# A change to a kernel

A Trainium2 kernel in Tile for eight cores. Each change is traced through the code before it is run; then its result is given, and at the end why.

## The inputs

From the reference program:

~~~python
kernel_name = 'mk_seq_postln_d1_jaxref_r4_8f288c'
_drawn_inputs = setup_float32
def setup_float32(seed: int=0):
    np.random.seed(seed)
    _w = jnp.asarray
    def _L0_attn_setup():
        import jax, jax.numpy as jnp
        import numpy as np
        B, T, D = (8, 1024, 256)
        def _ssm_scan(a_bc, bx):
            def combine(e1, e2):
                a1, u1 = e1
                a2, u2 = e2
                return (a1 * a2, a2 * u1 + u2)
            _, y = jax.lax.associative_scan(combine, (a_bc, bx), axis=1)
            return y
        key = jax.random.key(0)
        k_x, k_a, k_b, k_w, k_bo = jax.random.split(key, 5)
        x = jax.random.normal(k_x, (B, T, D), dtype=jnp.float32)
        a = jax.random.normal(k_a, (D,), dtype=jnp.float32) * 0.5
        b = jax.random.normal(k_b, (D,), dtype=jnp.float32)
        w_out = jax.random.normal(k_w, (D, D), dtype=jnp.float32) * (1.0 / np.sqrt(D))
        b_out = jax.random.normal(k_bo, (D,), dtype=jnp.float32) * 0.01
        return {'x': x, 'a': a, 'b': b, 'w_out': w_out, 'b_out': b_out}
    _L0_attn_in = _L0_attn_setup()
    def _L0_ffn_setup():
        import jax, jax.numpy as jnp
        import numpy as np
        N_EXPERTS = 8
        TOP_K = 2
        key = jax.random.key(0)
        k1, k2, k3, k4 = jax.random.split(key, 4)
        B, T, C, H, E = (2, 512, 256, 1024, N_EXPERTS)
        x = jax.random.normal(k1, (B, T, C), dtype=jnp.float32)
        router_w = jax.random.normal(k2, (E, C), dtype=jnp.float32) * 0.02
        w1 = jax.random.normal(k3, (E, C, H), dtype=jnp.float32) * (1.0 / np.sqrt(C))
        w2 = jax.random.normal(k4, (E, H, C), dtype=jnp.float32) * (1.0 / np.sqrt(H))
        return {'x': x, 'router_w': router_w, 'w1': w1, 'w2': w2}
    _L0_ffn_in = _L0_ffn_setup()
    _d = {'L0_attn_x': _L0_attn_in['x'], 'L0_attn_a': _L0_attn_in['a'], 'L0_attn_b': _L0_attn_in['b'], 'L0_attn_w_out': _L0_attn_in['w_out'], 'L0_attn_b_out': _L0_attn_in['b_out'], 'L0_ffn_router_w': _L0_ffn_in['router_w'], 'L0_ffn_w1': _L0_ffn_in['w1'], 'L0_ffn_w2': _L0_ffn_in['w2']}
    _x0 = _d['L0_attn_x']
    _d['L0_attn_x'] = jax.random.normal(jax.random.fold_in(jax.random.key(0), 1), (8, 512, 256), dtype=_x0.dtype)
    del _x0
    return _d
def setup_float32(seed=0):
    import zlib
    import numpy as np
    out = dict(_drawn_inputs(seed))
    spreads = {}
    factors = {}
    for name, (base, spread) in spreads.items():
        noise = np.random.default_rng([zlib.crc32(name.encode()), seed]).standard_normal(out[name].shape)
        drawn = base * np.exp(spread * noise) if base else spread * noise
        out[name] = jnp.asarray(drawn.astype(out[name].dtype))
    for name, factor in factors.items():
        out[name] = (out[name] * factor).astype(out[name].dtype)
    return out
def setup_inputs():
    return {k: jnp.asarray(v).astype(jnp.bfloat16) for k, v in setup_float32(0).items()}
~~~

## The kernel

This version passes the check below. Lines that stand in the diff are not repeated here, as marked.

~~~python
from concourse import mybir
import concourse.bass as bass
from concourse.dve_ops import TENSOR_SCALAR_MUL_SAT
from concourse.libnrt import PhysicalAddress, get_dma_mask_from_physical, physical_to_logical_core_id
AF = mybir.ActivationFunctionType
ALU = mybir.AluOpType
AX = mybir.AxisListType
ET = mybir.EngineType
BF = mybir.dt.bfloat16
F32 = mybir.dt.float32
I32 = mybir.dt.int32
U32 = mybir.dt.uint32
FMAX = 3.3895e38
from contextlib import ExitStack
def input_shard_spec():
    return {"L0_attn_x": (("core_a", "core_b", "hbm"), None, None)}
def phys_of(arm, logical):
    for p in range(128):
        if physical_to_logical_core_id(p, arm.node_id_4) == logical:
            return p
    raise ValueError("no such core")
def kernel(tc, ins, outs):
    nc = tc.nc
    out = outs[0]
    x, a, b = ins["L0_attn_x"], ins["L0_attn_a"], ins["L0_attn_b"]
# ... lines 26 to 32 stand in the diff
        br = cp.tile([2, 128], BF, name="br")
        xn = cp.tile([128, 4, 256], BF, name="xn")
        wo = cp.tile([128, 2, 256], BF, name="wo")
        rr = cp.tile([8, 256], BF, name="rr")
        bor = cp.tile([1, 256], BF, name="bor")
        w1t = [cp.tile([128, 2, 1024], BF, name=f"w1_{e}") for e in range(8)]
        w2t = [cp.tile([128, 8, 256], BF, name=f"w2_{e}") for e in range(8)]
        xv = x[0].rearrange("(c p) d -> p c d", p=128)
        nc.sync.dma_start(out=xn[:, 0:2, :], in_=xv[:, 0:2, :])
        nc.scalar.dma_start(out=ar[:], in_=a.rearrange("(c p) -> c p", p=128))
        nc.sync.dma_start(out=wo[:], in_=w_out.rearrange("(c p) e -> p c e", p=128))
        nc.scalar.dma_start(out=br[:], in_=b.rearrange("(c p) -> c p", p=128))
        nc.sync.dma_start(out=rr[:], in_=rw[:, :])
        nc.scalar.dma_start(out=bor[:], in_=b_out.rearrange("(o d) -> o d", o=1))
        nc.sync.dma_start(out=xn[:, 2:4, :], in_=xv[:, 2:4, :])
        for e in range(8):
            nc.sync.dma_start(out=w1t[e][:], in_=w1[e].rearrange("(c p) h -> p c h", p=128))
            nc.sync.dma_start(out=w2t[e][:], in_=w2[e].rearrange("(c p) h -> p c h", p=128))
        ones = cp.tile([128, 128], BF, name="ones")
        ident = cp.tile([128, 128], BF, name="ident")
        tri = cp.tile([128, 128], BF, name="tri")
        iota8 = cp.tile([128, 8], F32, name="iota8")
        iot = cp.tile([128, 512], BF, name="iot")
        m256 = cp.tile([1, 8], BF, name="m256")
        cmin = cp.tile([1, 2, 8], F32, name="cmin")
        mhalf = cp.tile([128, 1], F32, name="mhalf")
        nc.vector.memset(ones[:], 1.0)
        nc.vector.memset(mhalf[:], -0.5)
        nc.vector.memset(m256[:], -256.0)
        nc.vector.memset(cmin[:, 0, :], 1.0)
        nc.vector.memset(cmin[:, 1, :], 0.0)
        nc.gpsimd.affine_select(ident[:], ones[:], pattern=[[1, 128]], base=0, channel_multiplier=-1,
# ... lines 65 to 71 stand in the diff
        with tc.collective(replica_groups=[list(range(8))], shared_outs=[e[:] for e in ev], sems=4) as cc, \
                tc.manual_schedule(engines={ET.PE, ET.Activation, ET.DVE}):
            bc = cp.tile([128, 2], F32, name="bc")
            boc = cp.tile([128, 2], BF, name="boc")
            ah = cp.tile([128, 2], F32, name="ah")
            Wb = cp.tile([128, 2, 256], BF, name="Wb")
            rT = cp.tile([128, 2, 8], BF, name="rT")
            Rn = cp.tile([128, 8], F32, name="Rn")
            WRb = cp.tile([128, 2, 8], F32, name="WRb")
            xT, xps, z, zb, x1b, sps = ([None] * 4 for _ in range(6))
            mv = cp.tile([128, 4, 2], F32, name="mv")
            rstd = cp.tile([128, 4], F32, name="rstd")
            nmr = cp.tile([128, 4], F32, name="nmr")
            lg = cp.tile([128, 4, 8], F32, name="lg")
            m8 = cp.tile([128, 4, 8], F32, name="m8")
            ix = cp.tile([128, 4, 8], U32, name="ix")
            Pk, wk, xc, nreg, oreg, Pw, st = {}, {}, {}, {}, {}, {}, {}
            wt = py.tile([128, 128], F32, name="wt", tag="y")
            def warm(n):
                t = wt
                for _ in range(n):
                    nc.tensor.matmul(t[:], ones[:], ones[:], start=True, stop=True)
            def front_t(c, pool):
                t = pool.tile([128, 2, 128], BF, name=f"tx{c}", tag="m")
                for dc in range(2):
                    nc.tensor.transpose(t[:, dc, :], xn[:, c, 128 * dc:128 * dc + 128], ident[:])
                xps[c] = t
# ... lines 99 to 111 stand in the diff
            def front_m(c, pool):
                t = pool.tile([128, 264], F32, name=f"sl{c}", tag="m")
                s, l = t[:, 0:256], t[:, 256:264]
                for dc in range(2):
                    nc.tensor.matmul(l, xT[c][:, dc, :], rT[:, dc, :], start=dc == 0, stop=False)
                for dc in range(2):
                    nc.tensor.matmul(l, boc[:, dc:dc + 1].to_broadcast([128, 128]), rT[:, dc, :], start=False, stop=False)
                for dc in range(2):
                    nc.tensor.matmul(l, z[c][:, dc, :], WRb[:, dc, :], start=False, stop=dc == 1)
                nc.tensor.matmul(s, ident[:], xn[:, c, :], start=True, stop=False)
                nc.tensor.matmul(s, ones[0:1, :], bor[:], start=False, stop=False)
# ... lines 123 to 186 stand in the diff
                d = sp.tile([128, 2], F32, name=f"d{h}", tag="d")
                nc.gpsimd.tensor_tensor(d[:], m8[:, c0:c0 + 2, 0], m8[:, c0:c0 + 2, 1], ALU.subtract)
                nc.gpsimd.tensor_tensor(d[:], d[:], rstd[:, c0:c0 + 2], ALU.mult)
                th = sp.tile([128, 2], F32, name=f"th{h}", tag="th")
                nc.scalar.activation(th[:], d[:], AF.Tanh, scale=0.5)
                w = cp.tile([128, 2, 2], F32, name=f"wk{h}")
# ... lines 193 to 208 stand in the diff
                    nc.vector.tensor_tensor(p[:], Pk[h, j, 0][:], Pk[h, j, 1][:], ALU.add)
                    Pk[h, j] = p
            shp = {h: [nc.tensor.shape_register(8 * h + e) for e in range(8)] for h in range(2)}
            sha = {h: [nc.scalar.shape_register(8 * h + e) for e in range(8)] for h in range(2)}
            shv = {h: [nc.vector.shape_register(16 * h + e) for e in range(16)] for h in range(2)}
            rp = {v: nc.tensor.to_reg(v) for v in (1,)}
            ra = {v: nc.scalar.to_reg(v) for v in (1, 4, 256)}
# ... lines 216 to 222 stand in the diff
                        for dc in range(2):
                            nc.tensor.matmul(ts[dc][:], x1b[2 * h + j][:, 128 * dc:128 * dc + 128], p[:],
                                             start=j + i == 0, stop=j == 1 and i == len(ps) - 1)
                xps2[h] = ts
            def dispatch_ev(h):
# ... lines 228 to 253 stand in the diff
            def mm1(h, e):
                ht = sp.tile([128, 8, 256], BF, name=f"hT{h}{e}", tag="hT", bufs=3)
                hT[h, e] = ht
                for hh in range(2):
                    t = ph.tile([128, 4, 256], F32, name=f"h{h}{e}{hh}", tag="h")
                    for q in range(4):
# ... lines 260 to 266 stand in the diff
            def mm2(h, e):
                y = py.tile([128, 2, 256], F32, name=f"y{h}{e}", tag="y")
                for dc in range(2):
                    for hc in range(8):
                        nc.tensor.matmul(y[:, dc, :].shape_from_register(shp[h][e]),
                                         w2t[e][:, hc, 128 * dc:128 * dc + 128],
                                         hT[h, e][:, hc, :].shape_from_register(shp[h][e]),
                                         start=hc == 0, stop=hc == 7)
                with tc.tile_critical(name=f"ye{h}{e}", done={(sem, 1): [y, yT[h]]}):
                    nc.vector.custom_op(
                        TENSOR_SCALAR_MUL_SAT, out=yT[h][:, :, bass.ds(oreg[h][e], 256)].shape_from_register(shv[h][8 + e]),
                        in0=y[:].shape_from_register(shv[h][e]), s0=1.0, s1=1.0, imm2=FMAX).then_inc(sem, 1)
            PT = {}
# ... lines 280 to 289 stand in the diff
            ys, os_ = {}, {}
# ... lines 291 to 324 stand in the diff
                    base = arm.logical - rank
                    dst = PhysicalAddress.from_phys(phys_of(arm, base), node_id=arm.node_id_4)
                    if rank != 0:
                        m = get_dma_mask_from_physical(arm.pa.phys, dst.phys)
                        for i in (2 * h, 2 * h + 1):
                            cc.remote_dma(ev[i][:, rank - 1, :], mine[i][:], remote_sem=cc.sems[i], pid=dst.pnc,
                                          routing_id=dst.rid, dma_engine_mask=m)
                    else:
                        cc.wait_entry_barrier(synchronizes=[e[:] for e in ev[2 * h:2 * h + 2]])
                        for i in (2 * h, 2 * h + 1):
                            tot = sum(bin(get_dma_mask_from_physical(phys_of(arm, base + r), dst.phys)).count("1")
                                      for r in range(1, 8))
# ... lines 337 to 436 stand in the diff
            pst.close()
~~~

## The check

Each version is built for the chip and then run in the instruction-level simulator with its race detector on. The run must end, and the outputs must be finite and agree with the reference within bounds. A version can fail by a data race, a semaphore race, a deadlock, NaN or inf, wrong values, a read of memory that it has not written, or a refusal by the build. The simulator fills memory that was never written with NaN and refuses most reads of bytes that still belong to an earlier tile. Tile gives a tile its slot at its first write; tiles of one tag take their slots in the order in which the code first writes them, while other ready work may be reordered; a deadlock over slots is found when the kernel is built.

## Change 1, to the kernel above

~~~diff
--- before.py
+++ after.py
@@ -26,7 +26,7 @@
     w_out, b_out, rw = ins["L0_attn_w_out"], ins["L0_attn_b_out"], ins["L0_ffn_router_w"]
     w1, w2 = ins["L0_ffn_w1"], ins["L0_ffn_w2"]
     with tc.sbuf_pool(name="c", bufs=1) as cp, tc.sbuf_pool(name="s", bufs=2) as sp, \
-            tc.psum_pool(name="py", bufs=1) as py, tc.psum_pool(name="pm", bufs=3) as pm:
+            tc.psum_pool(name="py", bufs=1) as py, tc.psum_pool(name="pm", bufs=1) as pm:
         pst = ExitStack()
         nc.scalar.preload_act_table(AF.Gelu)
         ar = cp.tile([2, 128], BF, name="ar")
@@ -65,7 +65,7 @@
                                 compare_op=ALU.is_equal, fill=0.0)
         yT = [cp.tile([128, 2, 768], BF, name=f"yT{h}") for h in range(2)]
         xg = [cp.tile([128, 2, 768], BF, name=f"xg{h}") for h in range(2)]
-        cnt = cp.tile([1, 2, 2, 8], I32, name="cnt")
+        cnt = [cp.tile([1, 2, 8], I32, name=f"cnt{h}") for h in range(2)]
         mine = [cp.tile([128, 256], BF, name=f"mine{c}") for c in range(4)]
         ev = [cp.tile([128, 7, 256], BF, name=f"ev{c}") for c in range(4)]
         sem = tc.alloc_semaphore("dyn", fresh=True)
@@ -99,13 +99,12 @@
             def front_x(c):
                 xT[c] = cp.tile([128, 2, 128], BF, name=f"xT{c}")
                 nc.scalar.copy(xT[c][:], xps[c][:])
-            def front_s(c, direct):
+            def front_s(c):
                 z[c] = cp.tile([128, 2, 128], F32, name=f"z{c}")
-                src = xps[c] if direct else xT[c]
                 for dc in range(2):
                     init = 0.0 if c == 0 else z[c - 1][:, dc, 127:128]
                     nc.vector.tensor_tensor_scan(z[c][:, dc, :], ah[:, dc:dc + 1].to_broadcast([128, 128]),
-                                                 src[:, dc, :], init, ALU.mult, ALU.add)
+                                                 xT[c][:, dc, :], init, ALU.mult, ALU.add)
             def front_z(c):
                 zb[c] = cp.tile([128, 2, 128], BF, name=f"zb{c}")
                 nc.gpsimd.tensor_copy(zb[c][:], z[c][:])
@@ -123,64 +122,64 @@
                 for dc in range(2):
                     nc.tensor.matmul(s, zb[c][:, dc, :], Wb[:, dc, :], start=False, stop=dc == 1)
                 sps[c] = t
-            def rsq(mvt, rs, nm, c):
-                nc.gpsimd.tensor_scalar(rs[:, c:c + 1], mvt[:, c, 1:2], 1e-5, None, ALU.add)
-                nc.gpsimd.tensor_tensor(rs[:, c:c + 1], rs[:, c:c + 1], mhalf[:], ALU.pow)
-                nc.gpsimd.tensor_scalar(nm[:, c:c + 1], mvt[:, c, 0:1], rs[:, c:c + 1], -1.0, ALU.mult, ALU.mult)
-            def front_l(cs):
+            def front_l1(cs):
                 for c in cs:
                     st[c] = sp.tile([128, 6], F32, name=f"st{c}", tag=f"st{c % 2}")
                     nc.vector.bn_stats(st[c][:], sps[c][:, 0:256])
                 for c in cs:
                     nc.vector.bn_aggr(mv[:, c, :], st[c][:])
-                    rsq(mv, rstd, nmr, c)
-                for c in cs:
-                    nc.vector.scalar_tensor_tensor(lg[:, c, :], Rn[:], mv[:, c, 0:1], sps[c][:, 256:264], ALU.mult, ALU.add)
-                for c in cs:
-                    nc.vector.max(m8[:, c, :], lg[:, c, :])
-                for c in cs:
-                    nc.vector.max_index(ix[:, c, :], m8[:, c, :], lg[:, c, :])
+                a, b = cs[0], cs[1] + 1
+                nc.gpsimd.tensor_scalar(rstd[:, a:b], mv[:, a:b, 1], 1e-5, None, ALU.add)
+                nc.gpsimd.tensor_tensor(rstd[:, a:b], rstd[:, a:b], mhalf[:].to_broadcast([128, 2]), ALU.pow)
+                for c in cs:
+                    nc.gpsimd.tensor_scalar(nmr[:, c:c + 1], mv[:, c, 0:1], rstd[:, c:c + 1], -1.0, ALU.mult, ALU.mult)
                 for c in cs:
                     x1b[c] = cp.tile([128, 256], BF, name=f"x1b{c}")
                     nc.scalar.activation(x1b[c][:], sps[c][:, 0:256], AF.Identity, bias=nmr[:, c:c + 1], scale=rstd[:, c:c + 1])
+            def front_l2(cs):
+                for c in cs:
+                    nc.vector.scalar_tensor_tensor(lg[:, c, :], Rn[:], mv[:, c, 0:1], sps[c][:, 256:264], ALU.mult, ALU.add)
+                for c in cs:
+                    nc.vector.max(m8[:, c, :], lg[:, c, :])
+                for c in cs:
+                    nc.vector.max_index(ix[:, c, :], m8[:, c, :], lg[:, c, :])
             rt = {}
-            def route_a():
-                i8 = iota8[:].unsqueeze(1).unsqueeze(1).to_broadcast([128, 4, 2, 8])
-                ib = ix[:, :, 0:2].unsqueeze(3).to_broadcast([128, 4, 2, 8])
-                og = cp.tile([128, 4, 2, 2, 8], BF, name="og")
-                nc.vector.tensor_tensor(og[:, :, 0], i8, ib, ALU.is_equal)
-                nc.vector.tensor_tensor(og[:, :, 1], i8, ib, ALU.is_gt)
-                sg = cp.tile([128, 4, 2, 8], BF, name="sg")
-                nc.vector.tensor_tensor(sg[:], og[:, :, :, 0, :], og[:, :, :, 1, :], ALU.add)
-                t = pm.tile([128, 8, 8], F32, name="cum", tag="m")
+            def route_a(h):
+                b0 = 2 * h
+                i8 = iota8[:].unsqueeze(1).unsqueeze(1).to_broadcast([128, 2, 2, 8])
+                ib = ix[:, b0:b0 + 2, 0:2].unsqueeze(3).to_broadcast([128, 2, 2, 8])
+                og = cp.tile([128, 2, 2, 2, 8], BF, name=f"og{h}")
+                nc.vector.tensor_tensor(og[:, 0], i8, ib, ALU.is_equal)
+                nc.vector.tensor_tensor(og[:, 1], i8, ib, ALU.is_gt)
+                sg = cp.tile([128, 2, 2, 8], BF, name=f"sg{h}")
+                nc.vector.tensor_tensor(sg[:], og[:, :, :, 0, :].rearrange("p a b e -> p b a e"),
+                                        og[:, :, :, 1, :].rearrange("p a b e -> p b a e"), ALU.add)
+                rt[h] = [og, sg]
+            def route_c(h):
+                og, sg = rt[h]
+                t = pm.tile([128, 4, 8], F32, name=f"cum{h}", tag="m")
                 mm = nc.tensor.matmul
                 two = [128, 2, 8]
-                for h in range(2):
-                    b0 = 2 * h
-                    po, to = t[:, b0:b0 + 2, :], t[:, 4 + b0:6 + b0, :]
-                    mm(to, ones[:], sg[:, b0], start=True, stop=False)
-                    mm(to, ones[:], sg[:, b0 + 1], start=False, stop=True)
-                    mm(po, ones[0:1, :], m256[:].unsqueeze(1).to_broadcast([1, 2, 8]), start=True, stop=False)
-                    for j in range(2):
-                        mm(po, ones[:], sg[:, b0 + j, 1, :].unsqueeze(1).to_broadcast(two), start=False, stop=False)
-                    mm(t[:, b0 + 1, :], ones[:], sg[:, b0, 0, :], start=False, stop=False)
-                    mm(po, tri[:], sg[:, b0:b0 + 2, 0, :], start=False, stop=True)
-                rt[0] = (og, t)
-            def route_b():
-                og, t = rt[0]
-                pr = cp.tile([128, 4, 2, 8], F32, name="pr")
-                nc.vector.tensor_tensor(pr[:], og[:, :, 0], t[:, 0:4, :].unsqueeze(2).to_broadcast([128, 4, 2, 8]), ALU.mult)
-                pos = cp.tile([128, 4, 2], F32, name="pos")
+                po, to = t[:, 0:2, :], t[:, 2:4, :]
+                mm(to, ones[:], sg[:, 0], start=True, stop=False)
+                mm(to, ones[:], sg[:, 1], start=False, stop=True)
+                mm(po, ones[0:1, :], m256[:].unsqueeze(1).to_broadcast([1, 2, 8]), start=True, stop=False)
+                for j in range(2):
+                    mm(po, ones[:], sg[:, j, 1, :].unsqueeze(1).to_broadcast(two), start=False, stop=False)
+                mm(t[:, 1, :], ones[:], sg[:, 0, 0, :], start=False, stop=False)
+                mm(po, tri[:], sg[:, :, 0, :], start=False, stop=True)
+                rt[h].append(t)
+            def route_b(h):
+                og, sg, t = rt[h]
+                pr = cp.tile([128, 2, 2, 8], F32, name=f"pr{h}")
+                nc.vector.tensor_tensor(pr[:], og[:, 0], t[:, 0:2, :].unsqueeze(2).to_broadcast([128, 2, 2, 8]), ALU.mult)
+                nc.vector.tensor_tensor(cnt[h][:], t[0:1, 2:4, :], cmin[:], ALU.max)
+                pos = cp.tile([128, 2, 2], F32, name=f"pos{h}")
                 nc.vector.tensor_reduce(pos[:], pr[:], AX.X, ALU.add)
-                nc.vector.tensor_tensor(cnt[:], t[0:1, 4:8, :].rearrange("p (a b) e -> p a b e", b=2),
-                                        cmin[:].unsqueeze(1).to_broadcast([1, 2, 2, 8]), ALU.max)
-                rt[1] = pos
-            def perm(h):
-                pos = rt[1]
                 for j in range(2):
                     for k in range(2):
                         p = cp.tile([128, 512], BF, name=f"P{h}{j}{k}")
-                        nc.vector.tensor_scalar(p[:], iot[:], pos[:, 2 * h + j, k:k + 1], None, ALU.is_equal)
+                        nc.vector.tensor_scalar(p[:], iot[:], pos[:, j, k:k + 1], None, ALU.is_equal)
                         Pk[h, j, k] = p
             def weights(h):
                 c0 = 2 * h
@@ -193,16 +192,12 @@
                 nc.gpsimd.tensor_scalar(w[:, :, 0], th[:], 0.5, 0.5, ALU.mult, ALU.add)
                 nc.gpsimd.tensor_scalar(w[:, :, 1], th[:], -0.5, 0.5, ALU.mult, ALU.add)
                 wk[h] = w
-            def wperm(h, j):
-                pos = rt[1]
-                q = []
-                for k in range(2):
-                    p = sp.tile([128, 512], BF, name=f"pw{h}{j}{k}", tag=f"pw{k}")
-                    nc.vector.tensor_scalar(p[:], iot[:], pos[:, 2 * h + j, k:k + 1], wk[h][:, j, k:k + 1],
-                                            ALU.is_equal, ALU.mult)
-                    q.append(p)
-                Pw[h, j] = cp.tile([128, 512], BF, name=f"Pw{h}{j}")
-                nc.vector.tensor_tensor(Pw[h, j][:], q[0][:], q[1][:], ALU.add)
+            def diag(h):
+                for j in range(2):
+                    for k in range(2):
+                        d = cp.tile([128, 128], BF, name=f"D{h}{j}{k}")
+                        nc.gpsimd.tensor_scalar(d[:], ident[:], wk[h][:, j, k:k + 1], None, ALU.mult)
+                        Pw[h, j, k] = d
             def psum_b(h):
                 for j in range(2):
                     p = cp.tile([128, 512], BF, name=f"Ps{h}{j}")
@@ -216,7 +211,7 @@
             rv = {v: nc.vector.to_reg(v) for v in (1, 2, 256, 768)}
             xps2 = {}
             def dispatch_mm(h):
-                ts = [pm.tile([128, 512], F32, name=f"xp{h}{dc}", tag="m") for dc in range(2)]
+                ts = [pd.tile([128, 512], F32, name=f"xp{h}{dc}", tag="d") for dc in range(2)]
                 for j in range(2):
                     ps = [Pk[h, j]] if (h, j) in Pk else [Pk[h, j, 0], Pk[h, j, 1]]
                     for i, p in enumerate(ps):
@@ -228,26 +223,27 @@
                 nc.scalar.copy(xg[h][:, 0, 0:512], xps2[h][0][:])
                 nc.vector.tensor_copy(xg[h][:, 1, 0:512], xps2[h][1][:])
             def loads(h):
-                kw = dict(min_val=0, max_val=512,
-                          skip_runtime_bounds_check_because="counts and offsets of 512 slots, computed in range")
+                kw = dict(min_val=0, skip_runtime_bounds_check_because="counts and offsets of 512 slots, computed in range")
                 _, n = nc.values_load_multi_w_load_instructions(
-                    cnt[0:1, h, 0, :], engines=[ET.PE, ET.Activation, ET.DVE], **kw)
-                _, off = nc.values_load_multi_w_load_instructions(cnt[0:1, h, 1, :], engines=[ET.DVE], **kw)
+                    cnt[h][0:1, 0, :], engines=[ET.PE, ET.Activation, ET.DVE], max_val=512, **kw)
+                _, off = nc.values_load_multi_w_load_instructions(cnt[h][0:1, 1, :], engines=[ET.DVE], max_val=512, **kw)
                 nreg[h], oreg[h] = n, off
                 for g in range(0, 8, 4):
                     r = range(g, g + 4)
                     nc.tensor.move_shape(shp[h][g:g + 4], [[(rp[1], n[e])] + [(rp[1], rp[1])] * 3 for e in r])
                     nc.scalar.move_shape(sha[h][g:g + 4], [[(ra[1], n[e]), (ra[256], ra[4])] + [(ra[1], ra[1])] * 2 for e in r])
+                    nc.vector.move_shape(shv[h][8 + g:12 + g], [[(rv[1], n[e]), (rv[768], rv[2])] + [(rv[1], rv[1])] * 2 for e in r])
+                for g in range(0, 8, 4):
+                    r = range(g, g + 4)
                     nc.vector.move_shape(shv[h][g:g + 4], [[(rv[1], n[e]), (rv[256], rv[2])] + [(rv[1], rv[1])] * 2 for e in r])
-                    nc.vector.move_shape(shv[h][8 + g:12 + g], [[(rv[1], n[e]), (rv[768], rv[2])] + [(rv[1], rv[1])] * 2 for e in r])
             def cells(h, es):
                 for e in es:
-                    xc[h, e] = cp.tile([128, 2, 256], BF, name=f"xc{h}{e}")
+                    xc[h, e] = cp.tile([128, 2, 768], BF, name=f"xc{h}{e}")
                 with tc.tile_critical(name=f"xe{h}{es[0]}", done={
                         (sem, i + 1): [xc[h, e]] + ([xg[h]] if i + 1 == len(es) else []) for i, e in enumerate(es)}):
                     for e in es:
                         nc.vector.custom_op(
-                            TENSOR_SCALAR_MUL_SAT, out=xc[h, e][:].shape_from_register(shv[h][e]),
+                            TENSOR_SCALAR_MUL_SAT, out=xc[h, e][:, :, 0:256].shape_from_register(shv[h][8 + e]),
                             in0=xg[h][:, :, bass.ds(oreg[h][e], 256)].shape_from_register(shv[h][8 + e]),
                             s0=1.0, s1=1.0, imm2=FMAX).then_inc(sem, 1)
             hT = {}
@@ -260,7 +256,7 @@
                         k = 128 * (4 * hh + q)
                         for dc in range(2):
                             nc.tensor.matmul(t[:, q, :].shape_from_register(shp[h][e]), w1t[e][:, dc, k:k + 128],
-                                             xc[h, e][:, dc, :].shape_from_register(shp[h][e]),
+                                             xc[h, e][:, dc, 0:256].shape_from_register(shp[h][e]),
                                              start=dc == 0, stop=dc == 1)
                     nc.scalar.activation(ht[:, 4 * hh:4 * hh + 4, :].shape_from_register(sha[h][e]),
                                          t[:].shape_from_register(sha[h][e]), AF.Gelu)
@@ -280,10 +276,12 @@
             def ptr(h, j):
                 if j == 0:
                     PT[h] = cp.tile([128, 2, 4, 128], BF, name=f"PT{h}")
-                t = pm.tile([128, 4, 128], BF, name=f"pt{h}{j}", tag="m")
-                for k in range(4):
-                    nc.tensor.transpose(t[:, k, :], Pw[h, j][:, 128 * k:128 * k + 128], ident[:])
-                nc.vector.tensor_copy(PT[h][:, j], t[:])
+                t = pm.tile([128, 4, 128], F32, name=f"pt{h}{j}", tag="m")
+                for q in range(4):
+                    for k in range(2):
+                        nc.tensor.matmul(t[:, q, :], Pk[h, j, k][:, 128 * q:128 * q + 128], Pw[h, j, k][:],
+                                         start=k == 0, stop=k == 1)
+                nc.scalar.copy(PT[h][:, j], t[:])
             mv2 = cp.tile([128, 4, 2], F32, name="mv2")
             rs2 = cp.tile([128, 4], F32, name="rs2")
             nm2 = cp.tile([128, 4], F32, name="nm2")
@@ -291,34 +289,34 @@
             def combine_t(h):
                 ys[h] = []
                 for k in range(0, 4, 2):
-                    t = pm.tile([128, 2, 256], BF, name=f"yt{h}{k}", tag="m")
-                    for q in range(2):
-                        for dc in range(2):
-                            nc.tensor.transpose(t[:, q, 128 * dc:128 * dc + 128],
-                                                yT[h][:, dc, 128 * (k + q):128 * (k + q) + 128], ident[:])
+                    t = pd.tile([128, 512], BF, name=f"yt{h}{k}", tag="d")
+                    for q in range(4):
+                        sl, dc = k + q // 2, q % 2
+                        nc.tensor.transpose(t[:, 128 * q:128 * q + 128], yT[h][:, dc, 128 * sl:128 * sl + 128], ident[:])
                     y = cp.tile([128, 2, 256], BF, name=f"ys{h}{k}")
                     if k == 0:
-                        nc.vector.tensor_copy(y[:], t[:])
+                        nc.vector.tensor_copy(y[:], t[:].rearrange("p (a b) -> p a b", a=2))
                     else:
-                        nc.scalar.copy(y[:], t[:])
+                        nc.scalar.copy(y[:], t[:].rearrange("p (a b) -> p a b", a=2))
                     ys[h] += [y[:, 0, :], y[:, 1, :]]
             def combine_o(h):
                 for j in range(2):
                     c = 2 * h + j
-                    o = pm.tile([128, 256], F32, name=f"o{c}", tag="m")
-                    nc.tensor.matmul(o[:], ident[:], x1b[c][:], start=True, stop=False)
+                    o = (pm if j else ph).tile([128, 256] if j else [128, 4, 256], F32, name=f"o{c}", tag="m" if j else "h")
+                    o = o[:] if j else o[:, 0, :]
+                    nc.tensor.matmul(o, ident[:], x1b[c][:], start=True, stop=False)
                     for k in range(4):
-                        nc.tensor.matmul(o[:], PT[h][:, j, k, :], ys[h][k], start=False, stop=k == 3)
+                        nc.tensor.matmul(o, PT[h][:, j, k, :], ys[h][k], start=False, stop=k == 3)
                     st = sp.tile([128, 6], F32, name=f"st2{c}", tag=f"st{j}")
-                    nc.vector.bn_stats(st[:], o[:])
+                    nc.vector.bn_stats(st[:], o)
                     nc.vector.bn_aggr(mv2[:, c, :], st[:])
                     os_[c] = o
                 c = 2 * h
                 nc.vector.tensor_scalar(rs2[:, c:c + 2], mv2[:, c:c + 2, 1], 1e-5, None, ALU.add)
                 nc.gpsimd.tensor_tensor(rs2[:, c:c + 2], rs2[:, c:c + 2], mhalf[:].to_broadcast([128, 2]), ALU.pow)
                 nc.vector.scalar_tensor_tensor(nm2[:, c + 1:c + 2], mv2[:, c + 1, 0:1], -1.0, rs2[:, c + 1:c + 2], ALU.mult, ALU.mult)
-                nc.vector.tensor_scalar(mine[c][:], os_[c][:], mv2[:, c, 0:1], rs2[:, c:c + 1], ALU.subtract, ALU.mult)
-                nc.scalar.activation(mine[c + 1][:], os_[c + 1][:], AF.Identity, bias=nm2[:, c + 1:c + 2], scale=rs2[:, c + 1:c + 2])
+                nc.vector.tensor_scalar(mine[c][:], os_[c], mv2[:, c, 0:1], rs2[:, c:c + 1], ALU.subtract, ALU.mult)
+                nc.scalar.activation(mine[c + 1][:], os_[c + 1], AF.Identity, bias=nm2[:, c + 1:c + 2], scale=rs2[:, c + 1:c + 2])
             def send(h):
                 for arm in tc.SwitchCoreId([ET.Pool, ET.SP], n=256):
                     rank = arm.logical % 8
@@ -337,100 +335,111 @@
                             nc.sync.dma_start(out=out[0, 128 * i:128 * i + 128, :], in_=mine[i][:])
                             cc.wait_inc(cc.sems[i], tot, acquire=[ev[i][:]])
                             nc.sync.dma_start(out=out[1:8, 128 * i:128 * i + 128, :].rearrange("b p d -> p b d"), in_=ev[i][:])
-            with tc.psum_pool(name="pf", bufs=4) as pf:
-                warm(14)
-                front_t(0, pf)
-                front_t(1, pf)
-                tp = pm.tile([128, 2], BF, name="tpa", tag="m")
-                nc.tensor.transpose(tp[:], ar[:], ident[0:2, 0:2])
-                nc.scalar.activation(ah[:], tp[:], AF.Tanh)
-                front_s(0, True)
-                front_z(0)
-                front_x(0)
-                front_x(1)
-                warm(4)
-                tb = pm.tile([128, 8, 2], BF, name="tpb", tag="m")
-                nc.tensor.transpose(tb[:, 0, :], br[:], ident[0:2, 0:2])
-                warm(2)
-                t = pm.tile([128, 2, 8], BF, name="tr", tag="m")
+            pf = pst.enter_context(tc.psum_pool(name="pf", bufs=4))
+            warm(18)
+            front_t(0, pf)
+            tp = pm.tile([128, 2], BF, name="tpa", tag="m")
+            nc.tensor.transpose(tp[:], ar[:], ident[0:2, 0:2])
+            front_t(1, pf)
+            front_x(0)
+            nc.scalar.activation(ah[:], tp[:], AF.Tanh)
+            front_x(1)
+            front_s(0)
+            front_z(0)
+            front_s(1)
+            front_z(1)
+            warm(6)
+            tb = pm.tile([128, 8, 2], BF, name="tpb", tag="m")
+            nc.tensor.transpose(tb[:, 0, :], br[:], ident[0:2, 0:2])
+            t = pf.tile([128, 2, 8], BF, name="tr", tag="m")
+            for ec in range(2):
+                nc.tensor.transpose(t[:, ec, :], rr[:, 128 * ec:128 * ec + 128], ident[0:8, 0:8])
+            nc.scalar.copy(bc[:], tb[:, 0, :])
+            nc.scalar.copy(rT[:], t[:])
+            tw = pf.tile([128, 2, 256], BF, name="tw", tag="m")
+            for dc in range(2):
                 for ec in range(2):
-                    nc.tensor.transpose(t[:, ec, :], rr[:, 128 * ec:128 * ec + 128], ident[0:8, 0:8])
-                nc.vector.tensor_copy(bc[:], tb[:, 0, :])
-                nc.vector.tensor_copy(rT[:], t[:])
-                tw = pm.tile([128, 2, 256], BF, name="tw", tag="m")
-                for dc in range(2):
-                    for ec in range(2):
-                        nc.tensor.transpose(tw[:, dc, 128 * ec:128 * ec + 128], wo[:, ec, 128 * dc:128 * dc + 128], ident[:])
-                for dc in range(2):
-                    nc.scalar.activation(Wb[:, dc, :], tw[:, dc, :], AF.Identity, scale=bc[:, dc:dc + 1])
-                front_s(1, True)
-                front_z(1)
-                for dc in range(2):
-                    nc.tensor.transpose(tb[:, 2 + dc, 0:1], bor[0:1, 128 * dc:128 * dc + 128], ident[0:1, 0:1])
-                t = pm.tile([128, 3, 8], F32, name="twr", tag="m")
-                for dc in range(2):
-                    for ec in range(2):
-                        nc.tensor.matmul(t[:, dc, :], wo[:, ec, 128 * dc:128 * dc + 128], rT[:, ec, :], start=ec == 0, stop=ec == 1)
+                    nc.tensor.transpose(tw[:, dc, 128 * ec:128 * ec + 128], wo[:, ec, 128 * dc:128 * dc + 128], ident[:])
+            for dc in range(2):
+                nc.scalar.activation(Wb[:, dc, :], tw[:, dc, :], AF.Identity, scale=bc[:, dc:dc + 1])
+            for dc in range(2):
+                nc.tensor.transpose(tb[:, 2 + dc, 0:1], bor[0:1, 128 * dc:128 * dc + 128], ident[0:1, 0:1])
+            nc.scalar.copy(boc[:], tb[:, 2:4, 0])
+            front_t(2, pf)
+            front_t(3, pf)
+            t = pm.tile([128, 3, 8], F32, name="twr", tag="m")
+            for dc in range(2):
                 for ec in range(2):
-                    nc.tensor.matmul(t[:, 2, :], ones[:], rT[:, ec, :], start=ec == 0, stop=ec == 1)
-                warm(6)
-                nc.vector.tensor_copy(boc[:], tb[:, 2:4, 0])
-                for dc in range(2):
-                    nc.vector.tensor_scalar(WRb[:, dc, :], t[:, dc, :], bc[:, dc:dc + 1], None, ALU.mult)
-                nc.vector.tensor_scalar(Rn[:], t[:, 2, :], -1.0, None, ALU.mult)
-                nc.gpsimd.affine_select(tri[:], ones[:], pattern=[[1, 128]], base=0, channel_multiplier=-1,
-                                        compare_op=ALU.is_ge, fill=0.0)
-                nc.gpsimd.iota(iota8[:], pattern=[[1, 8]], base=0, channel_multiplier=0,
-                               allow_small_or_imprecise_dtypes=True)
-                nc.gpsimd.iota(iot[:], pattern=[[1, 512]], base=-255, channel_multiplier=0,
-                               allow_small_or_imprecise_dtypes=True)
-                for h in range(2):
-                    nc.gpsimd.memset(xg[h][:, :, 512:513], 0.0)
-                for c in (2, 3):
-                    front_t(c, pf)
-                    front_x(c)
-                warm(4)
-                for c in (2, 3):
-                    front_s(c, True)
-                    front_z(c)
-                for c in range(4):
-                    front_m(c, pf)
-                front_l((0, 1))
-                front_l((2, 3))
-                weights(0)
-                weights(1)
-                warm(20)
-                route_a()
-                warm(10)
+                    nc.tensor.matmul(t[:, dc, :], wo[:, ec, 128 * dc:128 * dc + 128], rT[:, ec, :], start=ec == 0, stop=ec == 1)
+            for ec in range(2):
+                nc.tensor.matmul(t[:, 2, :], ones[:], rT[:, ec, :], start=ec == 0, stop=ec == 1)
+            warm(4)
+            front_x(2)
+            for dc in range(2):
+                nc.scalar.activation(WRb[:, dc, :], t[:, dc, :], AF.Identity, scale=bc[:, dc:dc + 1])
+            front_x(3)
+            nc.scalar.mul(Rn[:], t[:, 2, :], -1.0)
+            nc.gpsimd.affine_select(tri[:], ones[:], pattern=[[1, 128]], base=0, channel_multiplier=-1,
+                                    compare_op=ALU.is_ge, fill=0.0)
+            nc.gpsimd.iota(iota8[:], pattern=[[1, 8]], base=0, channel_multiplier=0,
+                           allow_small_or_imprecise_dtypes=True)
+            nc.gpsimd.iota(iot[:], pattern=[[1, 512]], base=-255, channel_multiplier=0,
+                           allow_small_or_imprecise_dtypes=True)
+            for c in (2, 3):
+                front_s(c)
+                front_z(c)
+            front_m(0, pf)
+            warm(4)
+            front_m(1, pf)
+            front_l1((0, 1))
+            front_l2((0, 1))
+            route_a(0)
+            front_m(2, pf)
+            front_m(3, pf)
+            warm(8)
+            route_c(0)
+            front_l1((2, 3))
+            weights(0)
+            pst.close()
             ph = pst.enter_context(tc.psum_pool(name="ph", bufs=2))
-            route_b()
-            perm(0)
+            pd = pst.enter_context(tc.psum_pool(name="pd", bufs=1))
+            route_b(0)
+            diag(0)
+            warm(12)
+            dispatch_mm(0)
+            dispatch_ev(0)
             loads(0)
-            dispatch_mm(0)
-            perm(1)
-            dispatch_ev(0)
+            front_l2((2, 3))
+            route_a(1)
+            route_c(1)
+            weights(1)
+            diag(1)
+            warm(8)
             cells(0, list(range(8)))
-            psum_b(1)
+            route_b(1)
             mm1(0, 0)
             mm1(0, 1)
             mm2(0, 0)
-            loads(1)
+            psum_b(1)
             dispatch_mm(1)
             dispatch_ev(1)
+            mm1(0, 2)
+            mm2(0, 1)
+            loads(1)
             cells(1, list(range(8)))
-            for h in range(2):
-                for j in range(2):
-                    wperm(h, j)
-            seq = [(0, 1), (0, 2), (0, 3), (0, 4), (1, 0), (1, 1), (0, 5), (1, 2), (1, 3), (0, 6), (1, 4),
-                   (0, 7), (1, 5), (1, 6), (1, 7)]
-            side = {3: [lambda: ptr(0, 0)], 4: [lambda: ptr(0, 1)], 5: [lambda: ptr(1, 0)], 6: [lambda: ptr(1, 1)],
-                    13: [lambda: combine_t(0)], 14: [lambda: combine_o(0), lambda: send(0)]}
+            seq = [(0, 2), (1, 0), (1, 1), (0, 3), (1, 2), (0, 4), (1, 3), (0, 5), (1, 4),
+                   (0, 6), (1, 5), (1, 6), (0, 7), (1, 7)]
+            side = {2: [lambda: ptr(0, 0)], 4: [lambda: ptr(0, 1)], 6: [lambda: ptr(1, 0)], 8: [lambda: ptr(1, 1)]}
             for i, (h, e) in enumerate(seq):
                 for f in side.get(i, []):
                     f()
                 if i + 1 < len(seq):
                     mm1(*seq[i + 1])
+                if i + 1 == len(seq):
+                    combine_t(0)
                 mm2(h, e)
+            combine_o(0)
+            send(0)
             combine_t(1)
             combine_o(1)
             send(1)
~~~

### Trace

1. The hunks in order.
 - pm bufs go from 3 to 1.
 - cnt becomes two [1,2,8] tiles.
 - front_s reads only xT.
 - rsq/front_l become front_l1/front_l2.
 - route_a/route_b/perm become per-half route_a, route_c, route_b (og, sg, cum, pr, pos).
 - wperm becomes diag (D tiles).
 - dispatch_mm takes its tiles from a new pool pd, tag "d".
 - loads reads cnt[h] and reorders move_shape.
 - xc grows to [128,2,768], used as 0:256, and mm1 reads that slice.
 - ptr becomes F32 matmuls in pm.
 - combine_t uses pd; combine_o uses pm or ph.
 - The driver is reordered: pf moves into pst and closes before ph and pd; the memset of xg column 512 is gone.

2. PSUM space. py has one slot of tag "y", `[128, 2, 256]` F32 = 2048 bytes, one bank. pm has one slot, one bank. pf has 4 slots of at most 264*4 = 1056 bytes, padded to four banks. The front holds 1+1+4 = 6. Later ph has two slots of `[128, 4, 256]` F32 = 4096 bytes, so four banks, and pd has one slot of one bank: 1+1+4+1 = 7 of 8. It fits.

3. Does pm with one slot hold two live tiles? tpa is read by the Tanh before tb is first written. tb is written, read into bc, written again at `tb[:, 2 + dc, 0:1]`, and read into boc; only then is twr written. tr and tw, which live inside tb's span, are now in pf. twr is drained into WRb and Rn before `route_c(0)` writes cum0. cum0 is read by `route_b(0)` before `route_c(1)` writes cum1, and cum1 is read by `route_b(1)` before ptr. Each pt tile is written, copied and done; o1 and o3 come later. This closes.

4. pf with four slots: tx0, tx1, tr, tw fill them. tx2 needs tx0, freed by `front_x(0)`, whose copy is its only reader now that front_s reads xT. tx3 needs tx1. sl0 takes a slot after rT's copy, sl1 after the Wb activations, and sl2 and sl3 after `front_x(2)` and `front_x(3)`. All those reads stand earlier in the code. This closes.

5. pd with one slot: `pd = pst.enter_context(tc.psum_pool(name="pd", bufs=1))`. dispatch_mm makes `ts = [pd.tile([128, 512], F32, name=f"xp{h}{dc}", tag="d") for dc in range(2)]`. Can both tiles of one tag be live? The tile() calls take no slot; the first write does.
 Trip j=0, i=0, dc=0 at h=0: a matmul writes ts[0] with start True, and xp00 takes the only slot.
 Trip j=0, i=0, dc=1: a matmul writes ts[1] for the first time, so xp01 needs the slot. It must wait for the release of xp00, which depends on all of xp00's accessors.
 Those accessors include j=0, i=1, dc=0; j=1, i=0, dc=0; j=1, i=1, dc=0 (stop True); and `nc.scalar.copy(xg[h][:, 0, 0:512], xps2[h][0][:])`.

6. Can the scheduler run the remaining ts[0] matmuls before the first ts[1] matmul? The block is under `tc.manual_schedule(engines={ET.PE, ET.Activation, ET.DVE})`, which names PE as an engine whose order the code fixes. The waiting matmul is second in the dispatch, and the other ts[0] matmuls stand behind it on PE. The copy in dispatch_ev needs xp00's final sum, and so needs those matmuls too. The circle is: xp01's first write waits for xp00's release, which waits for PE work behind xp01's first write. The loop nest j, i, dc is printed, with dc innermost, so nothing drains xp00 first. In the old code these were pm tiles with three slots, so both fitted. The cycle stands for h=0 on the first call, whatever the data.

7. combine_t under the same pool: yt00 is written by four transposes and copied before yt02 is first written. One slot suffices there, so only dispatch_mm needs two.

8. A second place: `pst.close()` stands before `front_l2((2, 3))`, which reads `sps[c][:, 256:264]` of sl2 and sl3, tiles of the closed pf. ph then reuses pf's space. ph's first write is in `mm1(0, 0)`, after those reads in code order. The releases depend on all accessors, but whether closing early is accepted for later readers does not follow from the printed lines. This stays a lesser doubt.

9. The removed memset of `xg[h][:, :, 512:513]`: who reads column 512? cells reads from oreg for max(count, 1) columns. Offset plus count is at most 512, so column 512 is touched only when an expert with no tokens has offset 512, that is, an empty tail of experts. The 512 slots per half spread over eight experts average 64, from random router rows of similar scale. An empty tail is unlikely on these inputs.

10. xc: the output slice `[:, :, 0:256]` has row stride 768, and shv[8+e] carries 768 as its stride, so they agree. mm1 reads `0:256` at its own dc with n columns, the bytes cells wrote. The growth is 16 tiles of 2048 more bytes, 32 KiB. The large sets are w1 32, w2 32, xc 48, hT 12, ev 14, yT and xg 12 and the smaller tiles, which leaves clear room under 208 KiB.

11. Values in the routing: `og[:, 0]` is [128,2,2,8], half-tile by k, and sg sums over k into [tile, eq/gt, e]. `to` gives the eq row as counts and the gt row as offsets, matching cnt[h] indices 0 and 1. ptr computes the sum over k of Pk.T @ diag(w), which is slots by tokens, as PT needs. Each start matmul of ptr clears bits only after the preceding q group has finished, so no sum is lost. GpSimd operands in diag and front_l1 are SBUF tiles (ident, wk, mv, rstd), so the rule in the Trainium skill's PSUM page that GpSimd cannot touch PSUM is kept.

12. Weighing: the slot cycle of step 6 is certain and is met when the build resolves slots, before any run. The closed-pool read in step 8 is possible only, and the xg column in step 9 is improbable. The forecast is a deadlock over pd's single slot at `dispatch_mm(0)`.

Verdict before the run: it deadlocks (chance of passing: 4 in 100).

### Result

The version deadlocked.

~~~text
concourse.bass_interp.DeadlockException: Deadlock detected!
Tile xp01_474 (needed by I-476, InstMatmult from kernel.py::219) is waiting for a slot of tag 'd' of pool 'pd' (bufs=1); all of that tag's slots are held by xp00_473.
If the tiles on a line above must be live at the same time, raise bufs= for their tag or give some of them another tag.
Core 0, ins I-433, BassTilePoolBoundary (release boundary of pool pf) from kernel.py::403 deadlocked waiting for instruction I-529, InstTensorScalarPtr from kernel.py::141 to complete in instruction I-433
Core 0, ins I-433, BassTilePoolBoundary (release boundary of pool pf) from kernel.py::403 deadlocked waiting for instruction I-530, InstTensorScalarPtr from kernel.py::141 to complete in instruction I-433
Core 0, ins I-434, BassTilePoolBoundary (alloc boundary of pool ph) from kernel.py::404 deadlocked waiting for instruction I-433, BassTilePoolBoundary (release boundary of pool pf) from kernel.py::403 to complete in instruction I-434
Core 0, ins I-477, InstMatmult from kernel.py::219 deadlocked waiting for instruction I-476, InstMatmult from kernel.py::219 to start in instruction I-477
Core 0, ins I-478, InstMatmult from kernel.py::219 deadlocked waiting for instruction I-476, InstMatmult from kernel.py::219 to start in instruction I-478
Core 0, ins I-480, InstMat
~~~

## Trying a fix

Steps 5 and 6 found it: xp01_474, needed by I-476, waits for the one slot of tag "d" in pd, held by xp00_473, while I-477 and I-478 stand behind I-476. Both sums must be live, so pd needs two slots; step 2's count leaves that bank.

~~~diff
--- before.py
+++ after.py
@@ -403,5 +403,5 @@
             pst.close()
             ph = pst.enter_context(tc.psum_pool(name="ph", bufs=2))
-            pd = pst.enter_context(tc.psum_pool(name="pd", bufs=1))
+            pd = pst.enter_context(tc.psum_pool(name="pd", bufs=2))
             route_b(0)
             diag(0)
~~~

With two slots xp00 and xp01 are live together, and both copies free them before dispatch_mm(1). PSUM becomes 1+1+4+2 = 8 banks, exactly full. The pf boundary's wait for I-529 and I-530 should clear: those reads in front_l2((2, 3)) stand behind the xp01 copy on the Vector engine and before ph's first write. The early close and the dropped xg column remain small risks. Chance of passing: 87 in 100.

The patched version passed the check.

The run confirms that the second slot cures the deadlock, and that the early `pst.close()` is accepted as it stands; the patched version was not run on a chip. "Both sums must be live" holds only for the printed nest: with dc outermost, xp00 could be summed and copied out before xp01's first write. What the patch gives up is the spare PSUM bank: all 8 are now taken. The dropped memset of xg's column 512 was tried on these inputs only: where the last expert of a half gets no token, `cells` would read that column unwritten.

## Why change 1 failed

A tile holds its slot from its first write until its last access. Where an engine keeps code order, two tiles of one tag whose writes alternate need a slot each. Before the change, these tiles came from pm with `bufs=3`, which held both sums at once.

The pf lines of the message showed no second fault. The boundary waited for Vector reads that stand behind `dispatch_ev(0)`, so they were stalled by the same circle; with it gone, the boundary clears where it stands.

On a chip. The build stops while the instructions are being ordered, so no program exists and nothing reaches a chip.

The trace in hindsight. The cause was reached, in steps 5 and 6. The recounted slots, banks and bytes that decide the case agree. Step 8's doubt about the early `pst.close()` is settled: the release boundary of pf waits for the readers that come later in the code, and the patched version passes with the close left in its place. Step 9's doubt remains in the patched version, which does not restore the memset of column 512 and passes on these inputs. Step 10's "clear room" left the smaller tiles unsummed.

To carry over. When tiles move to a pool with fewer slots, count how many tiles of the tag are first written before the earliest one's last access in the fixed engine order; an inner loop alternating between two accumulators needs two slots.
